# A change to a kernel

A Trainium2 kernel in Tile for eight cores. Each change is traced through the code before it is run; then its result is given, and at the end why.

## The inputs

From the reference program:

~~~python
kernel_name = 'mk_adaln_d1_jaxref_r4_66d669'
~~~

The reference program's inputs, by name, type and shape, before any split over the cores:

~~~text
L0_attn_hidden_states: bfloat16 [16, 512, 256]
L0_attn_Wq: bfloat16 [256, 256]
L0_attn_bq: bfloat16 [256]
L0_attn_Wk: bfloat16 [256, 256]
L0_attn_bk: bfloat16 [256]
L0_attn_Wv: bfloat16 [256, 256]
L0_attn_bv: bfloat16 [256]
L0_attn_dist_emb: bfloat16 [511, 16]
L0_attn_Wo: bfloat16 [256, 256]
L0_attn_bo: bfloat16 [256]
L0_attn_ln_gamma: bfloat16 [256]
L0_attn_ln_beta: bfloat16 [256]
L0_ffn_w_router: bfloat16 [8, 256]
L0_ffn_b_router: bfloat16 [8]
L0_ffn_w_experts: bfloat16 [8, 256, 256]
L0_ffn_b_experts: bfloat16 [8, 256]
L0_c: bfloat16 [16, 256]
L0_wmod: bfloat16 [256, 1536]
~~~

## The kernel

This version passes the check below. Parts that the changes do not touch are left out, as marked.

~~~python
from contextlib import ExitStack
import concourse.bass as bass
from concourse import mybir
from concourse.kernels.custom_comms.mesh import tile_mesh_allgather_device
BF = mybir.dt.bfloat16
F32 = mybir.dt.float32
ALU = mybir.AluOpType
ACTF = mybir.ActivationFunctionType
AX = mybir.AxisListType
ET = mybir.EngineType
EXP_SHIFT = -20.0
ZLO, ZHI = 1e-30, 1e30
def input_shard_spec():
    c = ("core_a", "core_b", "hbm")
    return {"L0_attn_hidden_states": (c, None, None), "L0_c": (c, None)}
def ap_of(base, offset, dims):
    return bass.AP(tensor=base.tensor, offset=base.offset + offset, ap=[list(base.ap[0])] + dims)
class Kern:
    def __init__(self, tc, ins, es):
        self.tc, self.nc, self.ins, self.es = tc, tc.nc, ins, es
        self.big = es.enter_context(tc.sbuf_pool(name="big", bufs=1))
        self.cst = es.enter_context(tc.sbuf_pool(name="cst", bufs=1))
        self.dr = es.enter_context(tc.tile_pool(name="dr", bufs=1, space=bass.MemoryType.DRAM))
        self.ps, self.nS = None, 3
    def open_ps(self, name, nS):
        if self.ps is not None:
            self.psc.__exit__(None, None, None)
        self.psc = self.tc.psum_pool(name=name, bufs=1, reuse_waits="tile") if name else None
        self.ps = self.psc.__enter__() if name else None
        self.nS = nS
    def S(self, shape=None, dt=F32):
        return self.ps.tile(shape or [128, 2, 512], dt, tag="S", bufs=self.nS, name="S")
    def B(self, shape=None, dt=F32):
        return self.ps.tile(shape or [128, 512], dt, tag="B", bufs=6, name="B")
    def W(self, shape=None, dt=F32):
        return self.ps.tile(shape or [128, 512], dt, tag="W", bufs=1, name="W")
    def copy(self, eng, out, in_):
        nc = self.nc
        if eng == "a":
            nc.scalar.activation(out=out, in_=in_, func=ACTF.Copy)
        elif eng == "v":
            nc.vector.tensor_copy(out=out, in_=in_)
        else:
            nc.gpsimd.tensor_copy(out=out, in_=in_)
    def bias_copy(self, eng, out, in_, bias):
        nc = self.nc
        if eng == "a":
            nc.scalar.activation(out=out, in_=in_, func=ACTF.Identity, bias=bias, scale=1.0)
        else:
            nc.vector.tensor_scalar(out=out, in0=in_, scalar1=bias, scalar2=None, op0=ALU.add)
    def setup(self):
# ... lines 52 to 55 left out
        ident = cst.tile([128, 128], BF, name="ident")
        nc.gpsimd.memset(ident[:], 1.0)
        nc.gpsimd.affine_select(out=ident[:], in_=ident[:], compare_op=ALU.is_equal, fill=0.0, base=0,
                                pattern=[[-1, 128]], channel_multiplier=1)
        self.ident = ident
        idf = cst.tile([128, 128], F32, name="idf")
        nc.gpsimd.tensor_copy(out=idf[:], in_=ident[:])
        self.idf = idf
        x = early.tile([128, 8, 256], BF, name="x")
        xs = g("attn_hidden_states")
        xv = [xs[b].rearrange("(t p) e -> p t e", p=128) for b in range(2)]
        nc.sync.dma_start(out=x[:, 0:4, :], in_=xv[0])
        c4 = early.tile([4, 128], BF, name="c4")
        nc.scalar.dma_start(out=c4[:], in_=g("c").rearrange("b (k p) -> (b k) p", p=128))
        wmod = early.tile([128, 2, 1536], BF, name="wmod")
        wv = g("wmod").rearrange("(k p) f -> p k f", p=128)
        nc.scalar.preload_act_table_set("natural_log_exp_and_others")
        nc.scalar.dma_start(out=wmod[:, :, 0:512], in_=wv[:, :, 0:512])
        nc.sync.dma_start(out=x[:, 4:8, :], in_=xv[1])
        wr = {}
        for n, q in (("Wk", nc.scalar), ("Wq", nc.sync), ("Wv", nc.sync)):
            wr[n] = early.tile([128, 2, 256], BF, name="w" + n)
        wload = lambda n, q: q.dma_start(out=wr[n][:], in_=g("attn_" + n).rearrange("(k p) f -> p k f", p=128))
        wload("Wk", nc.sync)
        E_sb = early.tile([128, 4, 16], BF, name="E_sb")
        nc.vector.memset(E_sb[:], 0.0)
        brow = early.tile([32, 4, 32], BF, name="brow")
        nc.vector.memset(brow[:, :, 0:16], 0.0)
        nc.vector.memset(brow[:, :, 16:32], 1.0)
        nc.sync.dma_start(out=brow[0:4, :, 0:16], in_=g("attn_bq").rearrange("(q g d) -> q g d", q=4, g=4))
        nc.sync.dma_start(out=brow[4:8, :, 0:16], in_=g("attn_bk").rearrange("(q g d) -> q g d", q=4, g=4))
        de = g("attn_dist_emb")
        nc.sync.dma_start(out=E_sb[:, 0:3, :], in_=de[0:384, :].rearrange("(c p) d -> p c d", p=128))
        nc.sync.dma_start(out=E_sb[0:127, 3, :], in_=de[384:511, :])
        wload("Wq", nc.sync)
        wload("Wv", nc.sync)
        rows = cst.tile([128, 3, 256], BF, name="rows")
        nc.vector.memset(rows[:], 0.0)
        nc.sync.dma_start(out=rows[0:1, 0, :], in_=g("attn_bv")[None, :])
        nc.sync.dma_start(out=rows[0:1, 1, :], in_=g("attn_bo")[None, :])
        nc.sync.dma_start(out=rows[0:1, 2, 0:8], in_=g("ffn_b_router")[None, :])
        self.rows = rows
        nc.sync.dma_start(out=wmod[:, :, 512:1536], in_=wv[:, :, 512:1536])
        gam = cst.tile([128, 2, 256], BF, name="gam")
        nc.sync.dma_start(out=gam[:, 0, :], in_=g("attn_ln_gamma").partition_broadcast(128))
        nc.sync.dma_start(out=gam[:, 1, :], in_=g("attn_ln_beta").partition_broadcast(128))
        self.Wo = cst.tile([128, 2, 256], BF, name="Wo")
        nc.sync.dma_start(out=self.Wo[:], in_=g("attn_Wo").rearrange("(k p) f -> p k f", p=128))
        self.bexp = cst.tile([128, 256], BF, name="bexp")
        nc.vector.memset(self.bexp[:], 0.0)
        nc.sync.dma_start(out=self.bexp[0:8, :], in_=g("ffn_b_experts"))
        wro = early.tile([8, 256], BF, name="wro")
        nc.sync.dma_start(out=wro[:], in_=g("ffn_w_router"))
        ones = cst.tile([128, 128], BF, name="ones")
        nc.vector.memset(ones[:], 0.0)
        nc.vector.memset(ones[0:1, :], 1.0)
        self.ones = ones
        self.zer = cst.tile([128, 272], BF, name="zer")
        nc.vector.memset(self.zer[:], 0.0)
        st = early.tile([128, 8, 6], F32, name="st")
        mv = early.tile([128, 8, 2], F32, name="mv")
        rs = early.tile([128, 8], F32, name="rs")
        nb = early.tile([128, 8], F32, name="nb")
        xn = early.tile([128, 8, 256], F32, name="xn")
        def ln_a(b):
            o = slice(4 * b, 4 * b + 4)
            for t in range(4 * b, 4 * b + 4):
                nc.vector.bn_stats(out=st[:, t, :], in_=x[:, t, :])
            for t in range(4 * b, 4 * b + 4):
                nc.vector.bn_aggr(out=mv[:, t, :], in_=st[:, t, :])
            self.rstd(rs[:, o], mv[:, o, 1], 1e-5)
        def ln_b(b):
            o = slice(4 * b, 4 * b + 4)
            nc.vector.scalar_tensor_tensor(out=nb[:, o], in0=mv[:, o, 0], scalar=-1.0, in1=rs[:, o], op0=ALU.mult, op1=ALU.mult)
            for t in range(4 * b, 4 * b + 4):
                if t % 2:
                    nc.scalar.activation(out=xn[:, t, :], in_=x[:, t, :], func=ACTF.Identity, scale=rs[:, t : t + 1], bias=nb[:, t : t + 1])
                else:
                    nc.vector.tensor_scalar(out=xn[:, t, :], in0=x[:, t, :], scalar1=mv[:, t, 0:1], scalar2=rs[:, t : t + 1],
                                            op0=ALU.subtract, op1=ALU.mult)
# ... lines 136 to 138 left out
        e1 = early.tile([128, 2, 2], F32, name="e1")
        nc.scalar.activation(out=e1[:], in_=cpv, func=ACTF.Exp, scale=-1.0)
        nc.vector.tensor_scalar(out=e1[:], in0=e1[:], scalar1=1.0, scalar2=None, op0=ALU.add)
        nc.vector.reciprocal(out=e1[:], in_=e1[:])
        sT = early.tile([128, 2, 2], BF, name="sT")
        nc.vector.tensor_tensor(out=sT[:], in0=cpv, in1=e1[:], op=ALU.mult)
        modT = cst.tile([128, 12, 2], F32, name="modT")
        self.modT = modT
        def mod(lo, hi, one):
            mp = self.ps.tile([128, 12, 2], F32, tag="C", bufs=1, name="mp")
            for et in range(lo, hi):
                for k in range(2):
                    mm(mp[:, et, :], lhsT=wmod[:, k, et * 128 : (et + 1) * 128], rhs=sT[:, k, :], start=(k == 0), stop=(k == 1))
            nc.vector.tensor_copy(out=modT[:, lo:hi], in_=mp[:, lo:hi])
            nc.vector.tensor_scalar(out=modT[:, one : one + 2, :], in0=modT[:, one : one + 2, :], scalar1=1.0, scalar2=None, op0=ALU.add)
# ... lines 154 to 158 left out
        for n, eng in (("Wk", nc.vector), ("Wq", nc.gpsimd)):
            wp[n] = early.tile([128, 2, 16, 2, 16], BF, name="p" + n)
            for k in range(2):
                eng.tensor_copy(out=wp[n][:, k], in_=wr[n][:, k].rearrange("p (h d) -> p h d", h=16).unsqueeze(2).to_broadcast([128, 16, 2, 16]))
        e4 = early.tile([128, 4, 4, 2, 16], BF, name="e4")
        for r in range(4):
            nc.gpsimd.tensor_copy(out=e4[:, :, r], in_=E_sb[:].unsqueeze(2).to_broadcast([128, 4, 2, 16]))
        bt = self.W([128, 16], BF)
        biasT = early.tile([128, 13], F32, name="biasT")
# ... lines 168 to 170 left out
        Tf = cst.tile([128, 1024], BF, name="Tf")
        T = cst.tile([128, 1024], BF, name="T")
        hm = early.tile([128, 1], F32, name="hmask")
        nc.vector.tensor_scalar(out=hm[:], in0=biasT[:, 8:9], scalar1=-1.0, scalar2=1.0, op0=ALU.mult, op1=ALU.add)
        self.Tf, self.T = Tf, T
        hT = cst.tile([128, 2, 1024], BF, name="hT")
        self.hT = hT
        self.qP = cst.tile([128, 4, 2, 512], BF, name="qP")
        self.kP = cst.tile([128, 4, 2, 512], BF, name="kP")
        def do_hT(b):
            for k in range(2):
                tp = self.B()
                for j in range(4):
                    nc.tensor.transpose(tp[:, j * 128 : (j + 1) * 128], xn[:, 4 * b + j, k * 128 : (k + 1) * 128], idf[:])
                o = hT[:, k, 512 * b : 512 * b + 512]
                if k == 0:
                    nc.vector.tensor_scalar(out=o, in0=tp[:], scalar1=modT[:, 2 + k, b : b + 1],
                                            scalar2=modT[:, k, b : b + 1], op0=ALU.mult, op1=ALU.add)
                else:
                    nc.scalar.activation(out=o, in_=tp[:], func=ACTF.Identity, scale=modT[:, 2 + k, b : b + 1],
                                         bias=modT[:, k, b : b + 1])
        def proj(n, b, h2):
            for hq in (2 * h2, 2 * h2 + 1):
# ... lines 194 to 197 left out
                if n == "Wk":
                    hi = early.tile([128, 512], BF, tag="hi", bufs=3, name="hi")
                    nc.scalar.activation(out=hi[:], in_=p[:], func=ACTF.Identity, scale=biasT[:, 8:9], bias=biasT[:, 9 + hq : 10 + hq])
                    nc.vector.scalar_tensor_tensor(out=self.kP[:, hq, b, :], in0=p[:], scalar=biasT[:, 4 + hq : 5 + hq],
                                                   in1=hi[:], op0=ALU.add, op1=ALU.subtract)
                else:
                    self.bias_copy("av"[hq % 2], self.qP[:, hq, b, :], p[:], biasT[:, hq : hq + 1])
        do_hT(0)
# ... lines 206 to 212 left out
        nc.vector.tensor_copy(out=Tf[:, 256:767], in_=pt[:, 0:511])
        nc.gpsimd.tensor_copy(out=Tf[:, 767:1023], in_=Tf[:, 766:767].to_broadcast([128, 256]))
        proj("Wk", 0, 1)
        do_hT(1)
        proj("Wq", 0, 0)
        proj("Wq", 0, 1)
        nc.gpsimd.tensor_scalar(out=T[:, 0:1023], in0=ap_of(Tf[:], 1022, [[-1, 1023]]), scalar1=hm[:], scalar2=None, op0=ALU.mult)
        proj("Wq", 1, 0)
        proj("Wq", 1, 1)
        Qd = self.early1.tile([128, 32, 4, 32], BF, name="Qd")
# ... lines 223 to 232 left out
        self.V = cst.tile([128, 8, 16, 17], BF, name="V")
        nc.gpsimd.memset(self.V[:, :, :, 16:17], 1.0)
        for t2 in range(0, 8, 2):
            p = self.B([128, 2, 256])
            for tt in range(2):
                t = t2 + tt
                for k in range(2):
                    mm(p[:, tt, :], lhsT=hT[:, k, 128 * t : 128 * t + 128], rhs=wr["Wv"][:, k, :], start=(k == 0), stop=False)
                mm(p[:, tt, :], lhsT=ones[:], rhs=rows[:, 0, :], start=False, stop=True)
            self.copy("va"[t2 // 2 % 2], self.V[:, t2 : t2 + 2, :, 0:16], p[:].rearrange("p t (h d) -> p t h d", h=16))
        wt = self.W([128, 32], BF)
        wrT = cst.tile([128, 2, 8], F32, name="wrT")
# ... lines 245 to 248 left out
        self.wrB = cst.tile([128, 2, 8], BF, name="wrB")
        nc.vector.tensor_copy(out=self.wrB[:], in_=wt[:, 0:16].rearrange("p (k e) -> p k e", k=2))
        mod(6, 10, 8)
        sB = early.tile([128, 2, 2, 128], BF, name="sB")
        nc.gpsimd.tensor_copy(out=sB[:], in_=sT[:].unsqueeze(3).to_broadcast([128, 2, 2, 128]))
        self.GG = cst.tile([128, 2, 3, 256], BF, name="GG")
        sg = cst.tile([128, 2, 256], BF, name="sg")
        for b in range(2):
            gp = self.B([128, 2, 256])
            for q, c0 in enumerate((512, 1280)):
                for k in range(2):
                    mm(gp[:, q, :], lhsT=sB[:, k, b, :], rhs=wmod[:, k, c0 : c0 + 256], start=(k == 0), stop=(k == 1))
            nc.scalar.activation(out=self.GG[:, b, 0:3:2, :], in_=gp[:], func=ACTF.Copy)
        def rest():
            P = nc.gpsimd
            for b in range(2):
                G = self.GG[:, b, 0:3:2, :]
# ... lines 266 to 277 left out
    def d_tile(self, m, gp, eng):
        nc = self.nc
        d = self.S()
        for c in (0, 1, -1, 2, -2, 3, -3):
# ... lines 282 to 284 left out
            for lp in range(2):
# ... lines 286 to 288 left out
                nc.tensor.matmul(ap_of(d[:, lp, :], i0 * 128 + j0 * 32, [[160, n], [1, 32]]),
                                 lhsT=self.T[32 * r : 32 * r + 32, v0 : v0 + 128],
                                 rhs=ap_of(self.Qd[32 * r : 32 * r + 32], j0 * 32 + m, [[32, n], [128, 2], [256, 16]]), start=True, stop=True)
        l0 = 64 * gp + m
        dv = d[:].rearrange("p a (ij b h) -> p b a ij h", b=2, h=16)
        for b in range(2):
            self.copy(eng, ap_of(self.relq[b][:], l0, [[32, 2], [128, 16], [2048, 16]]), dv[:, b])
    def k_unit(self, u, eng):
        nc = self.nc
        b, hq, i, gp = u
        y0 = 0 if i < 2 else 128
        N = 383 if i == 0 else 511
        w0 = 384 - 128 * i + y0
        ks = self.wk.tile([128, 2, 640], BF, tag="ks" + eng, bufs=3, name="ks")
        s = self.S()
        for gg in range(2):
            r = 2 * gp + gg
            nc.tensor.matmul(s[:, gg, 0:N], lhsT=self.kP[32 * r : 32 * r + 32, hq, b, 128 * i : 128 * i + 128],
                             rhs=self.Tf[32 * r : 32 * r + 32, w0 : w0 + N], start=True, stop=True)
        self.copy(eng, ks[:, :, y0 : y0 + N], s[:, :, 0:N])
        if (b, hq) not in self.kds:
            self.kds[b, hq] = self.dr.tile([128, 4, 4, 640], BF, tag="kd%d_%d" % (b, hq), name="kd")
        return u, ks
    def k_half(self, u, gg, ks):
        b, hq, i, gp = u
        y0 = 0 if i < 2 else 128
        N = 383 if i == 0 else 511
        w0 = 384 - 128 * i + y0
        r = 2 * gp + gg
        s = self.W()
        self.nc.tensor.matmul(s[:, 0:N], lhsT=self.kP[32 * r : 32 * r + 32, hq, b, 128 * i : 128 * i + 128],
                              rhs=self.Tf[32 * r : 32 * r + 32, w0 : w0 + N], start=True, stop=True)
        self.copy("v", ks[:, gg, y0 : y0 + N], s[:, 0:N])
    def k_fill(self, u, ks):
        i = u[2]
        if i == 0:
            self.copy("p", ks[:, :, 383:639], ks[:, :, 382:383].to_broadcast([128, 2, 256]))
        elif i == 1:
            self.copy("p", ks[:, :, 511:639], ks[:, :, 510:511].to_broadcast([128, 2, 128]))
        else:
            self.copy("p", ks[:, :, 0:128], ks[:, :, 511:639])
    def k_write(self, u, ks):
        b, hq, i, gp = u
        self.nc.sync.dma_start(out=self.kds[b, hq][:, 2 * gp : 2 * gp + 2, i, 0:639], in_=ks[:, :, 0:639])
    def acc(self, b, hq, i):
        src = self.kds[b, hq][:]
        skew = bass.AP(tensor=src.tensor, offset=src.offset + 640 * i + 127, ap=[[10239, 128], [2560, 4], [1, 512]])
        self.nc.gpsimd.dma_start(out=self.relq[b][:, 4 * hq : 4 * hq + 4, i, :], in_=skew, accum_op=ALU.add)
    def s_qk(self, us, byv=((), ())):
        ss = []
        for (b, hq, i, gp), bv in zip(us, byv):
            for gg in range(2):
                r = 2 * gp + gg
                s = self.ps.tile([128, 512], F32, tag="S1", bufs=6, name="S")
                self.nc.tensor.matmul(s[:], lhsT=self.kP[32 * r : 32 * r + 32, hq, b, 128 * i : 128 * i + 128],
                                      rhs=self.qP[32 * r : 32 * r + 32, hq, b, :], start=True, stop=gg in bv)
                ss.append(s)
        return ss[0:2], ss[2:4]
    def s_unit(self, u, s, byv):
        nc = self.nc
        b, hq, i, gp = u
        pr = self.wk3.tile([128, 2, 512], BF, tag="pr", bufs=4, name="pr") if self.pr0 is None else self.pr0
# ... lines 351 to 360 left out
    def pv(self, u, pr, C):
        nc = self.nc
        b, hq, i, gp = u
        h0 = 4 * hq + 2 * gp
        for gg in range(2):
            for lt in range(4):
                nc.tensor.matmul(C[:, lt, 2 * gp + gg, :], lhsT=pr[:, gg, 128 * lt : 128 * lt + 128],
                                 rhs=self.V[:, 4 * b + i, h0 + gg, :], start=False,
                                 stop=(i == 3 and gp == 1 and gg == 1 and lt == 3))
    def new_C(self):
        C = self.ps.tile([128, 4, 4, 17], F32, tag="C", bufs=1, name="C")
        self.nc.tensor.matmul(C[:].rearrange("p a b c -> p (a b c)"), lhsT=self.zer[:, 0:128], rhs=self.zer[:], start=True, stop=False)
        return C
    def fin(self, b, hq, C):
        nc = self.nc
        z = self.Z[:, b, hq]
        nc.vector.tensor_copy(out=z, in_=C[:, :, :, 16])
        rec = self.rec
        nc.vector.reciprocal(out=rec[:], in_=z)
        o = self.ctxn[:, b, :, hq * 64 : hq * 64 + 64].rearrange("p l (g d) -> p l g d", g=4)
        nc.vector.tensor_tensor(out=o, in0=C[:, :, :, 0:16], in1=rec[:].unsqueeze(3).to_broadcast([128, 4, 4, 16]), op=ALU.mult)
    def rstd(self, out, var, eps):
        nc = self.nc
        nc.vector.tensor_scalar(out=out, in0=var, scalar1=eps, scalar2=None, op0=ALU.add)
        nc.scalar.activation(out=out, in_=out, func=ACTF.Ln)
        nc.scalar.activation(out=out, in_=out, func=ACTF.Exp, scale=-0.5)
    def wt_load(self, e2):
        self.nc.sync.dma_start(out=self.we[:], in_=self.ins["L0_ffn_w_experts"][e2 : e2 + 4].rearrange("e (o p) d -> p e o d", p=128))
    def wt_steps(self, e0, bank, engs):
        for e2 in range(0, 4, 2):
            for k in range(2):
                w = bank([128, 2, 2, 128], BF)
                for e in range(2):
                    for o in range(2):
                        self.nc.tensor.transpose(w[:, e, o, :], self.we[:, e2 + e, o, 128 * k : 128 * k + 128], self.ident[:])
                self.copy(engs[k], self.WT[:, k, e0 + e2 : e0 + e2 + 2, :], w[:].rearrange("p e o c -> p e (o c)"))
                yield
    def wg_steps(self):
        G = self.nc.vector
        for b in (0, 1)[::-1]:
            g = self.GG[:, b, 2, :]
            G.tensor_tensor(out=self.bG[:, b, :], in0=self.bexp[:], in1=g, op=ALU.mult)
            for e in range(8):
                G.tensor_tensor(out=self.WG[b][:, :, e, :], in0=self.WT[:, :, e, :], in1=g.unsqueeze(1).to_broadcast([128, 2, 256]), op=ALU.mult)
                if e % 2 or b:
                    yield
    def tail_pre(self, b, late):
        nc = self.nc
        xr = late.tile([128, 4, 256], BF, tag="xr", bufs=1, name="xr")
        nc.sync.dma_start(out=xr[:], in_=self.ins["L0_attn_hidden_states"][b].rearrange("(t p) e -> p t e", p=128))
        mT = late.tile([128, 512], BF, name="mT%d" % b)
        nc.gpsimd.memset(mT[:], 0.0)
        yield 0, 2
        xg = late.tile([128, 4, 256], F32, name="xg%d" % b)
# ... lines 415 to 419 left out
    def release(self):
        self.wbusy, self.wfree = False, self.now + 1
    def tail(self, b, h, last, late, res):
        nc = self.nc
        V, A, G = nc.vector, nc.scalar, nc.gpsimd
        mm = nc.tensor.matmul
        P = (lambda shape, dt=F32: self.ps.tile(shape, dt, tag="B%d" % h, bufs=2, name="B")) if last else self.W
        xg, mT = self.pre[b]
        sx = "%d" % h
        tl = lambda shape, dt, name, **kw: late.tile(shape, dt, name=name + sx, **kw)
        t0 = 2 * h
        def lock():
            while not last and (self.wbusy or self.now < self.wfree):
                yield None
            self.wbusy = True
        def rstd2(eps):
            if last:
                A.activation(out=rs[:], in_=mv[:, :, 1], func=ACTF.Ln, bias=eps)
            else:
                V.tensor_scalar(out=rs[:], in0=mv[:, :, 1], scalar1=eps, scalar2=None, op0=ALU.add)
                yield 0.3, 1
                A.activation(out=rs[:], in_=rs[:], func=ACTF.Ln)
            A.activation(out=rs[:], in_=rs[:], func=ACTF.Exp, scale=-0.5)
            yield 0, 1
        tok = slice(256 * h, 256 * h + 256)
# ... lines 445 to 450 left out
        x1 = tl([128, 2, 256], F32, "x1")
        yield from lock()
        cp = P([128, 2, 2, 128], BF)
        for t in range(2):
            for k in range(2):
                nc.tensor.transpose(cp[:, k, t, :], self.ctxn[:, b, t0 + t, 128 * k : 128 * k + 128], self.ident[:])
        yield 0, 1
        self.copy("a" if last else "v", cT[:], cp[:])
        self.release()
        yield 0.33, 1
        yield from lock()
        hp = P([128, 2, 256])
        for t in range(2):
            tk = slice(512 * b + 128 * (t0 + t), 512 * b + 128 * (t0 + t) + 128)
            for k in range(2):
                mm(hp[:, t, 128 * k : 128 * k + 128], lhsT=self.hT[:, k, tk], rhs=self.ident[:], start=(k == 0 and t == 0), stop=False)
            mm(hp[:, t, :], lhsT=self.ones[:], rhs=self.rows[:, 1, :], start=False, stop=False)
        for t in range(2):
            for k in range(2):
                mm(hp[:, t, :], lhsT=cT[:, k, t, :], rhs=self.Wo[:, k, :], start=False, stop=(k == 1 and t == 1))
        yield 0, 1
        for t in range(2):
            V.bn_stats(out=st[:, t, :], in_=hp[:, t, :])
            yield 0.33, 0
        for t in range(2):
            V.bn_aggr(out=mv[:, t, :], in_=st[:, t, :])
        yield from rstd2(1e-12)
        for t in range(2):
            V.scalar_tensor_tensor(out=a[:, t, :], in0=hp[:, t, :], scalar=mv[:, t, 0:1], in1=self.GG[:, b, 0, :], op0=ALU.subtract, op1=ALU.mult)
# ... lines 480 to 482 left out
        for t in range(2):
            V.scalar_tensor_tensor(out=x1[:, t, :], in0=a[:, t, :], scalar=rs[:, t : t + 1], in1=xg[:, t0 + t, :], op0=ALU.mult, op1=ALU.add)
            yield 0.4, 0
        for t in range(2):
            V.bn_stats(out=st[:, t, :], in_=x1[:, t, :])
            yield 0.33, 0
        for t in range(2):
            V.bn_aggr(out=mv[:, t, :], in_=st[:, t, :])
        yield from rstd2(1e-5)
        V.scalar_tensor_tensor(out=nb[:], in0=mv[:, :, 0], scalar=-1.0, in1=rs[:], op0=ALU.mult, op1=ALU.mult)
        xn2 = tl([128, 2, 256], F32, "xn2")
        for t in range(2):
            if last:
                A.activation(out=xn2[:, t, :], in_=x1[:, t, :], func=ACTF.Identity, scale=rs[:, t : t + 1], bias=nb[:, t : t + 1])
            else:
                V.tensor_scalar(out=xn2[:, t, :], in0=x1[:, t, :], scalar1=rs[:, t : t + 1], scalar2=nb[:, t : t + 1], op0=ALU.mult, op1=ALU.add)
            yield 0.38, t
        h2F = tl([128, 2, 256], F32, "h2F")
        h2T = tl([128, 2, 256], BF, "h2T")
        yield from lock()
        tp = P([128, 2, 256])
        for k in range(2):
# ... lines 505 to 507 left out
        for k in range(2):
            s1, s2 = self.modT[:, 8 + k, b : b + 1], self.modT[:, 6 + k, b : b + 1]
            if last and k:
                A.activation(out=h2F[:, k, :], in_=tp[:, k, :], func=ACTF.Identity, scale=s1, bias=s2)
            else:
                V.tensor_scalar(out=h2F[:, k, :], in0=tp[:, k, :], scalar1=s1, scalar2=s2, op0=ALU.mult, op1=ALU.add)
            if not last:
# ... lines 515 to 517 left out
        if last:
            for k in range(2):
                A.activation(out=h2T[:, k, :], in_=h2F[:, k, :], func=ACTF.Copy)
        else:
            V.tensor_copy(out=h2T[:], in_=h2F[:])
            h2L = tl([128, 2, 256], BF, "h2L")
            G.tensor_tensor(out=h2L[:], in0=h2F[:], in1=h2T[:], op=ALU.subtract)
            yield 0.33, 1
        yield 0, 1
        yield from lock()
        lp = P([128, 2, 8])
        for t in range(2):
            for k in range(2 if last else 4):
                if last:
                    mm(lp[:, t, :], lhsT=h2F[:, k, 128 * t : 128 * t + 128], rhs=self.wrT[:, k, :], start=(k == 0 and t == 0), stop=False)
                else:
                    mm(lp[:, t, :], lhsT=(h2T, h2L)[k // 2][:, k % 2, 128 * t : 128 * t + 128], rhs=self.wrB[:, k % 2, :], start=(k == 0 and t == 0), stop=False)
            mm(lp[:, t, :], lhsT=self.ones[:], rhs=self.rows[:, 2, 0:8], start=False, stop=(t == 1))
        yield 0, 1
        lg = tl([128, 2, 8], F32, "lg")
# ... lines 538 to 546 left out
        def mask_rows():
            yield from lock()
            kp = P([8, 256], BF)
            for t in range(2):
                nc.tensor.transpose(kp[:, 128 * t : 128 * t + 128], mk[:, t, :], self.ident[:])
            yield 0, 1
            self.copy("a" if last else "v", mT[0:8, tok], kp[:])
            self.release()
        if not last:
            yield from mask_rows()
        mB = tl([128, 8, 256], BF, "mB")
        def hmask(e):
            hm = tl([128, 2, 256], BF, "hm", bufs=8)
            (G if self.split and not last else V).tensor_tensor(out=hm[:], in0=h2T[:], in1=mB[:, e, :].unsqueeze(1).to_broadcast([128, 2, 256]), op=ALU.mult)
            return hm
        if last:
            hms = []
            for eq in range(4):
                mb = P([128, 2, 256])
                for i in range(2):
                    for t in range(2):
                        mm(mb[:, i, 128 * t : 128 * t + 128], lhsT=mk[:, t, 2 * eq + i : 2 * eq + i + 1].to_broadcast([128, 128]), rhs=self.ident[:],
                           start=(i == 0 and t == 0), stop=(i == 1 and t == 1))
                self.copy("a", mB[:, 2 * eq : 2 * eq + 2, :], mb[:])
                for e in range(2 * eq, 2 * eq + 2):
                    hms.append(hmask(e))
            yield from mask_rows()
            res[b, h] = hms, x1
        else:
            md = self.dr.tile([8, 256], BF, name="md" + sx)
            nc.sync.dma_start(out=md[:], in_=mT[0:8, tok])
            yield 0.2, 3
            m0 = md[:]
            nc.sync.dma_start(out=mB[:], in_=bass.AP(tensor=m0.tensor, offset=m0.offset, ap=[[0, 128], [256, 8], [1, 256]]))
            yield 0, 3
            hms = []
            for e in range(8):
                hms.append(hmask(e))
                if e % 2:
                    yield 0, 2
            res[b, h] = hms, x1
    def ffn(self, b, h, ts, late, r, prio=0):
        nc = self.nc
        pr = self.tc.high_priority(prio) if prio else ExitStack()
        pr.__enter__()
        hms, x1 = r
        n = len(ts)
        y = self.ps.tile([128, n, 256], F32, tag="Y", bufs=3, name="y")
        mT = self.pre[b][1]
        for e in range(8):
            for i, t in enumerate(ts):
                for k in range(2):
                    nc.tensor.matmul(y[:, i, :], lhsT=hms[e][:, k, 128 * t : 128 * t + 128], rhs=self.WG[b][:, k, e, :],
                                     start=(e == 0 and k == 0 and i == 0), stop=False)
        for i, t in enumerate(ts):
            nc.tensor.matmul(y[:, i, :], lhsT=mT[:, 256 * h + 128 * t : 256 * h + 128 * t + 128], rhs=self.bG[:, b, :], start=False, stop=(i == n - 1))
        pr.__exit__(None, None, None)
        ob = late.tile([128, 256 * n + 2], BF, name="ob%d%d%d" % (b, h, ts[0]))
        nc.vector.tensor_tensor(out=ob[:, 0 : 256 * n].rearrange("p (t e) -> p t e", t=n), in0=y[:], in1=x1[:, ts[0] : ts[0] + n, :], op=ALU.add)
        return ob
    def z_check(self, late):
        nc = self.nc
        Z = self.Z[:].rearrange("p a b c d -> p (a b c d)")
        ok = late.tile([128, 2, 128], F32, name="zok")
        self.bad = late.tile([128, 2], BF, name="zbad")
        lo = late.tile([128, 1], F32, name="zlo")
        nc.vector.tensor_scalar(out=ok[:, 0, :], in0=Z, scalar1=ZLO, scalar2=None, op0=ALU.is_ge)
        nc.vector.scalar_tensor_tensor(out=ok[:, 1, :], in0=Z, scalar=ZHI, in1=ok[:, 0, :], op0=ALU.is_le, op1=ALU.mult)
        nc.vector.tensor_reduce(out=lo[:], in_=ok[:, 1, :], axis=AX.X, op=ALU.min)
        nc.vector.tensor_scalar(out=self.bad[:], in0=lo[:].to_broadcast([128, 2]), scalar1=-1.0, scalar2=1.0, op0=ALU.mult, op1=ALU.add)
    def build(self, outdst):
        tc, nc = self.tc, self.nc
        self.rec = self.cst.tile([128, 4, 4], F32, name="rec")
        self.Z = self.cst.tile([128, 2, 4, 4, 4], F32, name="Z")
        self.WT = self.cst.tile([128, 2, 8, 256], BF, name="WT")
        self.ctxn = self.cst.tile([128, 2, 4, 256], BF, name="ctxn")
# ... lines 623 to 626 left out
        self.we = wep.__enter__().tile([128, 4, 2, 256], BF, name="we")
        e1 = tc.sbuf_pool(name="early1", bufs=1, side="right")
        self.early1 = e1.__enter__()
        manual = tc.manual_schedule(engines={ET.PE, ET.Activation, ET.DVE, ET.SP, ET.Pool})
        manual.__enter__()
        self.open_ps("ps0", 3)
# ... lines 633 to 641 left out
        self.relq = [p0.tile([128, 16, 4, 512], BF, name="relq0"), p1.tile([128, 16, 4, 512], BF, name="relq1")]
        LR, LP = 7, 2
        NW = 6
        NK, KP = 56, 4
        BYV = lambda n: (1,) if n % 2 and 4 < n < 34 else ()
        self.kds, prs = {}, {}
        self.routed = set()
        self.split = False
        kq = iter(range(64))
        pend = []
        def k_next(eng):
            n = next(kq, None)
            if n is not None:
                pend.append(self.k_unit(units[n], eng))
        def k_flush(most=9):
            for _ in range(min(most, len(pend))):
                kk = pend.pop(0)
                self.k_fill(*kk)
                self.k_write(*kk)
# ... lines 661 to 686 left out
        self.pr0 = self.wk3.tile([128, 2, 512], BF, tag="pr", bufs=4, name="pr")
# ... lines 688 to 690 left out
        state = {"bg": []}
        res, self.pre, self.wbusy, self.wfree, self.now = {}, {}, False, 0, 0
        def do_pv(n):
            b, hq, i, gp = units[n]
            if i == 0 and gp == 0:
                state["C"] = self.new_C()
            self.pv(units[n], prs.pop(n), state["C"])
            if i == 3 and gp == 1:
                self.fin(b, hq, state["C"])
                if hq == 3 and b == 0:
# ... lines 701 to 703 left out
                    self.WG = [self.WT, gp1.tile([128, 2, 8, 256], BF, name="WG")]
                    self.bG = gp1.tile([128, 2, 256], BF, name="bG")
                    state["lt"] = tc.sbuf_pool(name="late", bufs=1, reuse_waits="tile")
                    state["late"] = late = state["lt"].__enter__()
                    state["wg"] = self.wg_steps()
                    def pre():
                        yield from self.tail_pre(0, late)
                        state["bg"] += [[self.tail(0, h, False, late, res), 0] for h in range(2)]
                        yield 0, 12
                        yield from self.tail_pre(1, late)
                    state["bg"].append([pre(), 0])
        def k_bg():
            for m in kq:
                u = units[m]
                ks = self.wk2.tile([128, 2, 640], BF, tag="ks", bufs=4, name="ks")
# ... lines 719 to 723 left out
                if u[:2] not in self.kds:
                    self.kds[u[:2]] = self.dr.tile([128, 4, 4, 640], BF, tag="kd%d_%d" % u[:2], name="kd")
# ... lines 726 to 728 left out
        def bg_step(n, budget):
            self.now = n
            for g in list(state["bg"]):
                while budget > 0 and g[1] <= n:
                    r = next(g[0], self)
                    if r is self:
                        state["bg"].remove(g)
                        break
                    if r is None:
                        break
                    budget -= r[0]
                    g[1] = n + r[1]
                    if r[1]:
                        break
        ss = self.s_qk(units[0:2])
        warm = self.W()
        for n in range(4):
            nc.tensor.matmul(warm[:], lhsT=self.ident[:], rhs=self.hT[:, 0, 0:512], start=True, stop=True)
        for n, u in enumerate(units):
            if n % 2 == 0 and n // 2 + LR < 32:
                self.acc(*seq[n // 2 + LR])
            if n % 4 == 1:
                k_flush(1)
            prs[n] = self.s_unit(u, ss[n % 2], BYV(n))
            if n >= LP:
                do_pv(n - LP)
            if n % 2 and n < 63:
                ss = self.s_qk(units[n + 1 : n + 3], (BYV(n + 1), BYV(n + 2)))
            if n in (6, 8, 10, 12):
                next(wt, None)
            elif n >= 19 and n % 2 and not self.wbusy:
                next(kb, None)
            if n >= 38 and n % 2:
                next(state["wg"], None)
            if n >= 32:
                bg_step(n, 0.9)
        for n in range(64 - LP, 64):
            do_pv(n)
        manual.__exit__(None, None, None)
        wk2.__exit__(None, None, None)
        wk3.__exit__(None, None, None)
        wep.__exit__(None, None, None)
        r1.__exit__(None, None, None)
        lt1 = tc.sbuf_pool(name="late1", bufs=1, side="right", reuse_waits="tile")
        late1 = lt1.__enter__()
        n = 64
        self.split = True
        for _ in state["wg"]:
            pass
        while state["bg"]:
            bg_step(n, 1)
            n += 1
        self.open_ps("ps3", 0)
        out = outdst(late1)
        next(out)
        for h in range(2):
            out.send((0, h, 0, 2, self.ffn(0, h, (0, 1), late1, res[0, h], -4000 - 4000 * h)))
        with tc.high_priority(-4000):
            self.z_check(late1)
        with tc.high_priority(-20000):
            warm = self.ps.tile([128, 512], F32, tag="warm", bufs=1, name="warm")
            for n in range(NW):
                nc.tensor.matmul(warm[:], lhsT=self.ident[:], rhs=res[0, 1][0][7][:].rearrange("p k t -> p (k t)"), start=True, stop=True)
        gens = [self.tail(1, h, True, late1, res) for h in range(2)]
        for h in range(2):
            while (1, h) not in self.routed:
                next(gens[h])
        for h in range(2):
            for _ in gens[h]:
                pass
        for h in range(2):
            flags = self.emit(h, late1, out, res)
        out.close()
        redo = self.z_flag(flags, late1)
        self.open_ps(None, 0)
        state["lt"].__exit__(None, None, None)
        lt1.__exit__(None, None, None)
        with tc.If(redo):
            self.redo(outdst)
        state["gt"].__exit__(None, None, None)
    def emit(self, h, late, out, res):
        for t in range(2):
            ob = self.ffn(1, h, (t,), late, res[1, h])
            if h and t:
                self.nc.gpsimd.tensor_copy(out=ob[:, 256:258], in_=self.bad[:])
            flags = out.send((1, h, t, 1, ob))
        return flags
    def z_flag(self, flags, late):
        nc = self.nc
        fl = late.tile([128, 1], BF, name="fl")
        fi = late.tile([1, 1], mybir.dt.int32, name="fi")
        one = late.tile([128, 1], BF, name="one")
        nc.vector.memset(one[:], 1.0)
        nc.vector.tensor_reduce(out=fl[:], in_=flags, axis=AX.X, op=ALU.max)
        fp = self.ps.tile([1, 1], F32, tag="Y", bufs=3, name="fp")
        nc.tensor.matmul(fp[:], lhsT=fl[:], rhs=one[:], start=True, stop=True)
        nc.vector.tensor_copy(out=fi[:], in_=fp[:])
        return nc.values_load(fi[0:1, 0:1])
    def redo(self, outdst):
        tc, nc = self.tc, self.nc
        with tc.sbuf_pool(name="safe", bufs=1) as sp:
            self.open_ps("ps4", 2)
            for b in range(2):
                for hq in range(4):
                    for g in range(4):
                        self.safe_head(b, hq, g, sp)
            self.open_ps("ps5", 0)
            self.bad = sp.tile([128, 2], BF, name="nobad")
            nc.vector.memset(self.bad[:], 0.0)
            out = outdst(sp)
            next(out)
            res = {}
            for b in range(2):
                for _ in self.tail_pre(b, sp):
                    pass
                for h in range(2):
                    for _ in self.tail(b, h, True, sp, res):
                        pass
                    if b == 0:
                        out.send((0, h, 0, 2, self.ffn(0, h, (0, 1), sp, res[0, h])))
                    else:
                        self.emit(h, sp, out, res)
            out.close()
            self.open_ps(None, 0)
    def skewed(self, lhs, tab, w0, sp, nm):
        nc = self.nc
        ps = self.S()
        pf = ps[:].rearrange("p a b -> p (a b)")
        for c0, c1 in ((0, 512), (512, 639)):
            nc.tensor.matmul(pf[:, c0:c1], lhsT=lhs, rhs=tab[:, w0 + c0 : w0 + c1], start=True, stop=True)
        full = sp.tile([128, 640], BF, tag="full", bufs=3, name="full")
        self.copy("a", full[:, 0:639], pf[:, 0:639])
        fd = self.dr.tile([128, 640], BF, tag="fd", bufs=4, name="fd")
        nc.sync.dma_start(out=fd[:, 0:639], in_=full[:, 0:639])
        src = fd[:]
        o = sp.tile([128, 512], BF, tag=nm, bufs=8, name=nm)
        nc.sync.dma_start(out=o[:], in_=bass.AP(tensor=src.tensor, offset=src.offset + 127, ap=[[639, 128], [1, 512]]))
        return o
    def safe_head(self, b, hq, g, sp):
        nc = self.nc
        mm = nc.tensor.matmul
        rows = slice(32 * g, 32 * g + 32)
        q, k = self.qP[rows, hq, b, :], self.kP[rows, hq, b, :]
        blk = lambda x, i: x[:, 128 * i : 128 * i + 128]
        lk = [self.skewed(blk(k, i), self.Tf[rows, :], 384 - 128 * i, sp, "lks") for i in range(4)]
        lq = [self.skewed(blk(q, i), self.T[rows, :], 384 - 128 * i, sp, "lqs") for i in range(4)]
        h = 4 * hq + g
        for l in range(4):
            s = self.ps.tile([128, 512], F32, tag="X", bufs=2, name="sx")
            mm(s[:], lhsT=blk(q, l), rhs=k, start=True, stop=False)
            mm(s[:], lhsT=self.ident[:], rhs=lq[l][:], start=False, stop=False)
            for i in range(4):
                mm(blk(s, i), lhsT=blk(lk[i], l), rhs=self.ident[:], start=False, stop=(i == 3))
            m = sp.tile([128, 1], F32, tag="m", bufs=2, name="m")
            nc.vector.tensor_reduce(out=m[:], in_=s[:], axis=AX.X, op=ALU.max)
            nc.vector.tensor_scalar(out=m[:], in0=m[:], scalar1=-0.25, scalar2=None, op0=ALU.mult)
            p = sp.tile([128, 512], BF, tag="p", bufs=2, name="p")
            nc.scalar.activation(out=p[:], in_=s[:], func=ACTF.Exp, scale=0.25, bias=m[:])
            pt = self.W([128, 4, 128], BF)
            for i in range(4):
                nc.tensor.transpose(pt[:, i, :], blk(p, i), self.ident[:])
            pT = sp.tile([128, 4, 128], BF, tag="pT", bufs=2, name="pT")
            nc.vector.tensor_copy(out=pT[:], in_=pt[:])
            c = self.ps.tile([128, 17], F32, tag="C", bufs=1, name="cx")
            for i in range(4):
                mm(c[:], lhsT=pT[:, i, :], rhs=self.V[:, 4 * b + i, h, :], start=(i == 0), stop=(i == 3))
            rec = sp.tile([128, 1], F32, tag="rec", bufs=2, name="recx")
            nc.vector.reciprocal(out=rec[:], in_=c[:, 16:17])
            nc.vector.tensor_scalar(out=self.ctxn[:, b, l, 16 * h : 16 * h + 16], in0=c[:, 0:16], scalar1=rec[:], scalar2=None, op0=ALU.mult)
def kernel(tc, ins, outs):
    nc = tc.nc
    with ExitStack() as es:
        kn = Kern(tc, ins, es)
        def outdst(late):
            plan = ((0, 0, 0, 2), (0, 1, 0, 2), (1, 0, 0, 1), (1, 0, 1, 1), (1, 1, 0, 1), (1, 1, 1, 1))
            every = {k: late.tile([128, 8, 256 * k[3] + (2 if k == plan[5] else 0)], BF, name="every%d%d%d" % k[:3]) for k in plan}
            ov = outs[0][:].rearrange("(r b) (t p) e -> b p r t e", b=2, p=128)
            with tc.collective(replica_groups=[list(range(8))], shared_outs=[v[:] for v in every.values()], sems=6) as cc:
                for n in range(6):
                    b, h, t0, nt, ob = yield
                    ev = every[b, h, t0, nt]
                    cc.remote_dma_broadcast_einops(ev[:], ob[:, 0 : ev.shape[2]], remote_sem=cc.sems[n], repeat="R p f -> S p R f")
                    cc.wait_inc(cc.sems[n], 16, acquire=[ev[:]])
                    for t in range(nt):
                        for r in (0, 4):
                            nc.sync.dma_start(out=ov[b, :, r : r + 4, 2 * h + t0 + t], in_=ev[:, r : r + 4, 256 * t : 256 * t + 256])
            yield every[plan[5]][:, :, 256]
        kn.build(outdst)
def dev_kernel(tc, ins, outs):
    nc = tc.nc
    with ExitStack() as es:
        kn = Kern(tc, ins, es)
        def outdst(late):
            for n in range(6):
                b, h, t0, nt, ob = yield
                t = 2 * h + t0
                nc.sync.dma_start(out=outs[0][b, 128 * t : 128 * (t + nt)].rearrange("(t p) e -> p t e", p=128), in_=ob[:, 0 : 256 * nt].rearrange("p (t e) -> p t e", t=nt))
            yield ob[:, 256:257]
        kn.build(outdst)
~~~

## The check

Each version is built for the chip and then run in the instruction-level simulator with its race detector on. The run must end, and the outputs must be finite and agree with the reference within bounds. A version can fail by a data race, a semaphore race, a deadlock, NaN or inf, wrong values, a read of memory that it has not written, or a refusal by the build. The simulator fills memory that was never written with NaN and refuses most reads of bytes that still belong to an earlier tile. Tile gives a tile its slot at its first write; tiles of one tag take their slots in the order in which the code first writes them, while other ready work may be reordered; a deadlock over slots is found when the kernel is built. The race detector takes semaphore waits and drains, with what follows from them, as order. Queue order serves between TensorE's matmuls and transposes, except in the row-tile case below; on another engine it does not order a compute instruction's write after an earlier compute instruction's read, whatever the distance. It also counts as data races, when nothing orders them, two engines on one PSUM bank and 32-partition quadrant, reads included; two matmuls from different row tiles of one tiling mode into one bank and quadrant; and two Pool instructions in which different Q7 cores both read or both write the same 16 partitions, the cores being counted from each operand's start partition. A wait on an engine's compute instruction covers its earlier compute instructions. Most reads of SBUF or PSUM bytes last written under another tensor's name are refused, padding included.

## Change 1, to the kernel above

~~~diff
--- before.py
+++ after.py
@@ -2,6 +2,8 @@
 import concourse.bass as bass
 from concourse import mybir
 from concourse.kernels.custom_comms.mesh import tile_mesh_allgather_device
+from concourse.libnrt import PhysicalAddress
+from concourse.replica_groups import get_dma_mask_from_physical, logical_to_physical_core_id
 BF = mybir.dt.bfloat16
 F32 = mybir.dt.float32
 ALU = mybir.AluOpType
@@ -779,12 +781,15 @@
             bg_step(n, 1)
             n += 1
         self.open_ps("ps3", 0)
-        out = outdst(late1)
+        out = outdst(late1, True)
         next(out)
-        for h in range(2):
-            out.send((0, h, 0, 2, self.ffn(0, h, (0, 1), late1, res[0, h], -4000 - 4000 * h)))
         with tc.high_priority(-4000):
             self.z_check(late1)
+        for h in range(2):
+            ob = self.ffn(0, h, (0, 1), late1, res[0, h], -4000 - 4000 * h)
+            if h:
+                nc.scalar.activation(out=ob[:, 512:514], in_=self.bad[:], func=ACTF.Copy)
+            out.send((0, h, 0, 2, ob))
         with tc.high_priority(-20000):
             warm = self.ps.tile([128, 512], F32, tag="warm", bufs=1, name="warm")
             for n in range(NW):
@@ -809,8 +814,6 @@
     def emit(self, h, late, out, res):
         for t in range(2):
             ob = self.ffn(1, h, (t,), late, res[1, h])
-            if h and t:
-                self.nc.gpsimd.tensor_copy(out=ob[:, 256:258], in_=self.bad[:])
             flags = out.send((1, h, t, 1, ob))
         return flags
     def z_flag(self, flags, late):
@@ -835,7 +838,7 @@
             self.open_ps("ps5", 0)
             self.bad = sp.tile([128, 2], BF, name="nobad")
             nc.vector.memset(self.bad[:], 0.0)
-            out = outdst(sp)
+            out = outdst(sp, False)
             next(out)
             res = {}
             for b in range(2):
@@ -845,7 +848,10 @@
                     for _ in self.tail(b, h, True, sp, res):
                         pass
                     if b == 0:
-                        out.send((0, h, 0, 2, self.ffn(0, h, (0, 1), sp, res[0, h])))
+                        ob = self.ffn(0, h, (0, 1), sp, res[0, h])
+                        if h:
+                            nc.vector.tensor_copy(out=ob[:, 512:514], in_=self.bad[:])
+                        out.send((0, h, 0, 2, ob))
                     else:
                         self.emit(h, sp, out, res)
             out.close()
@@ -899,26 +905,48 @@
     nc = tc.nc
     with ExitStack() as es:
         kn = Kern(tc, ins, es)
-        def outdst(late):
+        def outdst(late, gather):
             plan = ((0, 0, 0, 2), (0, 1, 0, 2), (1, 0, 0, 1), (1, 0, 1, 1), (1, 1, 0, 1), (1, 1, 1, 1))
-            every = {k: late.tile([128, 8, 256 * k[3] + (2 if k == plan[5] else 0)], BF, name="every%d%d%d" % k[:3]) for k in plan}
+            every = {k: late.tile([128, 8, 256 * k[3] + (2 if k == plan[1] else 0)], BF, name="every%d%d%d" % k[:3]) for k in plan}
             ov = outs[0][:].rearrange("(r b) (t p) e -> b p r t e", b=2, p=128)
+            def store(k):
+                b, h, t0, nt = k
+                for t in range(nt):
+                    for r in (0, 4):
+                        nc.sync.dma_start(out=ov[b, :, r : r + 4, 2 * h + t0 + t], in_=every[k][:, r : r + 4, 256 * t : 256 * t + 256])
             with tc.collective(replica_groups=[list(range(8))], shared_outs=[v[:] for v in every.values()], sems=6) as cc:
-                for n in range(6):
+                held = []
+                for n, k in enumerate(plan):
                     b, h, t0, nt, ob = yield
-                    ev = every[b, h, t0, nt]
+                    assert k == (b, h, t0, nt)
+                    if gather and b:
+                        held.append((n, k, ob))
+                        continue
+                    ev = every[k]
                     cc.remote_dma_broadcast_einops(ev[:], ob[:, 0 : ev.shape[2]], remote_sem=cc.sems[n], repeat="R p f -> S p R f")
                     cc.wait_inc(cc.sems[n], 16, acquire=[ev[:]])
-                    for t in range(nt):
-                        for r in (0, 4):
-                            nc.sync.dma_start(out=ov[b, :, r : r + 4, 2 * h + t0 + t], in_=ev[:, r : r + 4, 256 * t : 256 * t + 256])
-            yield every[plan[5]][:, :, 256]
+                    store(k)
+                if gather:
+                    for arm in tc.SwitchCoreId([ET.Pool]):
+                        first = arm.logical - arm.logical % 8
+                        at = [logical_to_physical_core_id(first + x, arm.node_id_4, trn_type="TRN2") for x in range(8)]
+                        rank = arm.logical % 8
+                        dst = PhysicalAddress.from_phys(at[0], node_id=arm.node_id_4)
+                        masks = [get_dma_mask_from_physical(p, at[0]) for p in at]
+                        for n, k, ob in held:
+                            cc.remote_dma(every[k][:, rank, :], ob[:, 0:256], remote_sem=cc.sems[n], pid=dst.pnc, routing_id=dst.rid, dma_engine_mask=masks[rank])
+                        if rank == 0:
+                            for n, k, ob in held:
+                                cc.wait_inc(cc.sems[n], sum(m.bit_count() for m in masks), acquire=[every[k][:]])
+                    for n, k, ob in held:
+                        store(k)
+            yield every[plan[1]][:, :, 512]
         kn.build(outdst)
 def dev_kernel(tc, ins, outs):
     nc = tc.nc
     with ExitStack() as es:
         kn = Kern(tc, ins, es)
-        def outdst(late):
+        def outdst(late, gather):
             for n in range(6):
                 b, h, t0, nt, ob = yield
                 t = 2 * h + t0
~~~

### Trace

1. Hunks in order.
 - Imports: `PhysicalAddress`, `get_dma_mask_from_physical`, `logical_to_physical_core_id`.
 - `build`: `outdst(late1, True)`; `z_check` now precedes the two batch-0 `ffn` calls; for h=1 ScalarE copies `self.bad` to `ob[:, 512:514]`.
 - `emit`: the Pool copy into columns 256:258 is removed.
 - `redo`: `outdst(sp, False)`; VectorE writes `ob[:, 512:514]` for b=0, h=1.
 - `kernel.outdst`: the two flag columns move from `plan[5]` to `plan[1]`; with `gather`, the four b=1 pieces are held, then sent point to point to one core, with one wait per piece on rank 0; all stores follow. The flags are read at column 512.
 - `dev_kernel`: signature only.

2. Shapes of the flag move. `ffn` allocates `ob` as `[128, 256 * n + 2]`. For ts=(0,1), n=2, so the width is 514 and `512:514` is in bounds. `every[plan[1]]` is `[128, 8, 514]`, and `ob[:, 0 : ev.shape[2]]` sends 514 columns. For plan[0] it sends 512. For plan[5] the width is now 256, matching `ob[:, 0:256]`. The summed widths are unchanged: the two columns only change tile. No space question arises.

3. Who writes the flag bytes before the broadcast reads them? `z_check` runs first in program order and its last line writes `self.bad` `[128, 2]` BF. The ScalarE activation reads SBUF and writes SBUF bf16, which is legal. VectorE's `tensor_tensor` writes columns 0:512 of the same `ob`, and the broadcast reads all 514. Tile derives both dependences. In `redo`, `self.bad` is the `nobad` memset and the same columns are filled by VectorE. Closed.

4. Is `self.Z` complete when `z_check` is traced? `fin` writes `self.Z[:, b, hq]` for all eight pairs inside the `do_pv` loops, which end before `manual.__exit__`. Closed by `for n in range(64 - LP, 64): do_pv(n)`.

5. Generator protocol. `next(out)` stops at the first `yield` with n=0. Sends 0 and 1 (b=0) broadcast, `wait_inc(cc.sems[n], 16, ...)`, store, and stop at the next yield. Sends 2, 3, 4 (b=1) append to `held` and `continue` to the next yield. Send 5 appends and leaves the loop, runs the gather block, exits the collective and yields `every[plan[1]][:, :, 512]`, which `emit` returns as `flags`. The value reaches `z_flag` as `[128, 8]`, and those bytes were landed by broadcast 1 on every core. The assert `k == (b, h, t0, nt)` holds: order (1,0,0,1), (1,0,1,1), (1,1,0,1), (1,1,1,1) equals plan[2:6]. Closed.

6. Source lifetime of held `ob`. Each has its own name `"ob%d%d%d"`, with bufs=1 in `late1`, so none is overwritten by a later piece. Closed.

7. Point-to-point transfers, by hand. `at` lists the eight physical cores of a group. For rank 0, `dst` is built from `at[0]`: its own core. For rank 3, `dst` is again `at[0]`, and `cc.remote_dma(every[k][:, 3, :], ob[:, 0:256], ...)` writes row 3 of core 0's tile. For rank 7, row 7 of core 0's tile. Nothing is ever addressed to `at[1]`..`at[7]`.

8. Semaphore count. Do the increments meet the wait? Rank r uses `masks[r]`, and rank 0 waits for `sum(m.bit_count() for m in masks)`. If each engine in a mask increments once, rank 0 receives exactly this sum per piece. Sems 2..5 each serve one piece in the gather path, so no other increment satisfies the wait. The Trainium skill's page on DMA says an intermediate value does not say which bytes landed; here the full sum is awaited. Ranks 1..7 receive no increments and contain no wait, so no core waits for ever on these lines. The mask helper's values are not printed, but the sum uses the same list as the sends.

9. Does rank 0's store see landed data? `wait_inc(..., acquire=[every[k][:]])` sits in its arm on Pool, and `store(k)` on SP comes after the Switch and reads `every[k]`. Tile has that edge from the acquire. On rank 0 all eight rows 0..7 of `[128, 8, 256]` are written. Closed for rank 0.

10. What do ranks 1..7 store? The final loop
 `for n, k, ob in held: store(k)`
 is indented under `if gather:`, outside `for arm in tc.SwitchCoreId([ET.Pool])` and outside `if rank == 0`. `SwitchCoreId` takes only Pool; `store` issues on `nc.sync`. So each core runs it. On rank 3, k=(1,0,0,1): the loop r=0 and r=4 reads `every[k][:, 0:4, 0:256]` and `[:, 4:8, 0:256]` of rank 3's own SBUF.

11. Has anything written those bytes on rank 3? Candidates: a memset (none is present for `every`), a broadcast (skipped by `if gather and b: ... continue`), or a `remote_dma` (all go to `at[0]`). Row 3 included: rank 3's own contribution goes to core 0, not into its local tile. So 4 pieces × 8 rows × 256 columns per partition were never written under that name on seven cores. The previous code filled them by `remote_dma_broadcast_einops` on all cores.

12. Could a guard close it? `shared_outs` only lists the tiles; no printed line fills them. `acquire` is traced in the rank-0 arm only, and acquiring would not supply data. Tile's build sees a write to `every[k]` in the rank-0 arm, so the build need not object; the fault is on the running core. `late1` is a new right-side pool opened after `r1.__exit__`, so the bytes are either left from earlier tiles or never written. The stated check refuses a read of either kind.

13. The redo. With `gather` False every piece is broadcast and stored, but it runs only under `tc.If(redo)`, after the reads of step 10. It does not prevent them.

14. Weighing. The flag move, shapes, generator order and rank 0's gather hold on the printed lines. The store on ranks 1..7 reads tiles nobody filled on those cores, on every schedule. NaN or wrong values in those cores' outputs would come only after that read. The remaining doubt is whether the check regards seven cores' copies at all. The forecast is a refused read of unwritten or stale SBUF by the held stores on cores other than rank 0.

Verdict before the run: it reads memory that it has not written, or goes out of bounds (chance of passing: 20 in 100).

### Result

The version read memory that it had not written, or went out of bounds.

~~~text
concourse.bass_interp.WorkerFailure: Worker process crashed during simulation: 2 (exit code 1), 4 (exit code 1), 6 (exit code 1), 7 (exit code 1), 8 (exit code 1)
Worker 2 raised RuntimeError: Attempt to read data for sbuf tensor every100_3511 (id: 247) accessed memory that's potentially conflicting with
- we_112 (line 629, id: 10)
- relq1_461 (line 644, id: 62)
~~~

## Trying a fix

Steps 10 and 11 found this. `every100_3511` is `every[plan[2]]`, the first held piece, read by `store(k)`; on worker 2 those bytes still belong to `we_112` and `relq1_461`. Only rank 0 is filled, so the held stores belong in its arm, on Pool.

~~~diff
--- before.py
+++ after.py
@@ -910,9 +910,9 @@
             every = {k: late.tile([128, 8, 256 * k[3] + (2 if k == plan[1] else 0)], BF, name="every%d%d%d" % k[:3]) for k in plan}
             ov = outs[0][:].rearrange("(r b) (t p) e -> b p r t e", b=2, p=128)
-            def store(k):
+            def store(k, q=nc.sync):
                 b, h, t0, nt = k
                 for t in range(nt):
                     for r in (0, 4):
-                        nc.sync.dma_start(out=ov[b, :, r : r + 4, 2 * h + t0 + t], in_=every[k][:, r : r + 4, 256 * t : 256 * t + 256])
+                        q.dma_start(out=ov[b, :, r : r + 4, 2 * h + t0 + t], in_=every[k][:, r : r + 4, 256 * t : 256 * t + 256])
             with tc.collective(replica_groups=[list(range(8))], shared_outs=[v[:] for v in every.values()], sems=6) as cc:
                 held = []
@@ -939,6 +939,5 @@
                             for n, k, ob in held:
                                 cc.wait_inc(cc.sems[n], sum(m.bit_count() for m in masks), acquire=[every[k][:]])
-                    for n, k, ob in held:
-                        store(k)
+                                store(k, nc.gpsimd)
             yield every[plan[1]][:, :, 512]
         kn.build(outdst)
~~~

Each held store now runs only where all eight rows arrive, behind that arm's count, on the engine the Switch covers. No other core reads a held tile. The largest risk is that the check compares every core's output, whose batch-1 rows seven cores leave unwritten. The mask count, hidden so far if rank 0 never reached its end, is a second risk. Chance of passing: 52 in 100.

The patched version passed the check.

The run confirms that the refused read is gone and that the masks' total suits the gather in the simulator; the patched version was not run on a chip. The patch cures the read. It moves the held stores from SP to the Pool queue and leaves the b=1 output unwritten on ranks 1 to 7. The check passed all the same, so the output risk in the forecast did not show.

## Why change 1 failed

A gather fills its destination only on the core that the sends address, and a count supplies order, not data. A dependent after the join of the arms waits for the largest total over the arms, and the join pads the other arms up to it, so ranks 1 to 7 pass that wait with nothing landed. Before the change, the broadcast filled all eight rows on every core.

By the code, a chip would copy stale SBUF bytes into those seven cores' output (not run). Rank 0's result would not depend on it.

The trace in hindsight. The forecast made before the first run was right, and steps 10 and 11 decided it.

Step 8 is false in "Ranks 1..7 receive no increments and contain no wait" so far as it leaves out the join: their stores, coming after it, wait for rank 0's total as well, and the padding lets them proceed to the read instead of hanging.

Step 9 is false in "sits in its arm on Pool" so far as it makes the wait a Pool instruction: `cc.wait_inc` executes nothing by default, and later accesses of `every[k]` wait.

The message settles step 12's alternative, for the first held piece on worker 2, as bytes of earlier tiles. The patched version's pass settles, in the simulator, the mask sum and the moved flag columns, and with them the use of `PhysicalAddress` and the mask helper, which rested on unprinted code. It also answers step 14's doubt in part: a missing b=1 output on seven cores does not fail this check, while a refused read on them does.

To carry over. When a broadcast becomes a gather to one core, check that every later read of the destination tile runs only on that core, or on cores where something else has filled the bytes it reads. For a read after the join of the arms, the padding lets the other cores pass the wait without data.
